# A change to a kernel

A Trainium2 kernel in raw Bass. Each change is traced through the code before it is run; then its result is given, and at the end why.

## The inputs

From the reference program:

~~~python
kernel_name = 'mk_gnn_resnorm_d4_gnn_r16_31a1ea'
~~~

The reference program's inputs, by name, type and shape:

~~~text
x: float32 [3125, 64]
src: int32 [103125]
dst: int32 [103125]
edge_attr_16: float32 [103125, 16]
edge_type_16: int32 [103125]
edge_type_4: int32 [103125]
edge_weight1: float32 [103125, 1]
L0_gnn_We: float32 [16, 64]
L0_gnn_be: float32 [64]
L0_gnn_W1: float32 [64, 64]
L0_gnn_b1: float32 [64]
L0_gnn_W2: float32 [64, 64]
L0_gnn_b2: float32 [64]
L1_gnn_We1: float32 [64, 128]
L1_gnn_as_e1: float32 [8, 16]
L1_gnn_ad_e1: float32 [8, 16]
L1_gnn_b_e1: float32 [128]
L1_gnn_bn1_g: float32 [128]
L1_gnn_bn1_b: float32 [128]
L1_gnn_We2: float32 [128, 256]
L1_gnn_as_e2: float32 [8, 32]
L1_gnn_ad_e2: float32 [8, 32]
L1_gnn_b_e2: float32 [32]
L1_gnn_Wd1: float32 [32, 128]
L1_gnn_as_d1: float32 [8, 16]
L1_gnn_ad_d1: float32 [8, 16]
L1_gnn_b_d1: float32 [128]
L1_gnn_bn2_g: float32 [128]
L1_gnn_bn2_b: float32 [128]
L1_gnn_Wd2: float32 [128, 512]
L1_gnn_as_d2: float32 [8, 64]
L1_gnn_ad_d2: float32 [8, 64]
L1_gnn_b_d2: float32 [64]
L2_gnn_W: float32 [4, 64, 64]
L2_gnn_b: float32 [4, 64]
L2_gnn_w_ih: float32 [192, 64]
L2_gnn_w_hh: float32 [192, 64]
L2_gnn_b_ih: float32 [192]
L2_gnn_b_hh: float32 [192]
L3_gnn_weight: float32 [16, 64, 64]
~~~

## The kernel

This version passes the check below. Parts that the changes do not touch are left out, as marked.

~~~python
from contextlib import ExitStack
import concourse.bass as bass
from concourse import mybir
ALU = mybir.AluOpType
ACT = mybir.ActivationFunctionType
AX = mybir.AxisListType.X
# ... lines 7 to 23 stand in the diff
CHUNKS = [(0, 4), (4, 4), (8, 4), (12, 1)]
NC_ = len(CHUNKS)
SW = 128 * NS
KG = 16
GR = [(c, min(KG, NT - c)) for c in range(0, NT, KG)]
NGR = len(GR)
SPL = 4064
class Sig:
    def __init__(self, sem, step=1):
        self.sem, self.step, self.sent, self.taken = sem, step, 0, 0
    def one(self):
        self.sent += self.step
        return self.sem, self.step
    def now(self):
        return self.sem, self.sent
# ... lines 39 to 41 left out
def build(nc, I, out):
    with ExitStack() as ctx:
# ... lines 44 to 47 left out
        def sig(name):
            return Sig(ctx.enter_context(nc.semaphore(name)))
        def dsig(name):
            return Sig(ctx.enter_context(nc.semaphore(name)), 16)
        def dram(name, shape, dt=F32):
            return nc.dram_tensor(name, shape, dt).ap()
        ps = [ctx.enter_context(nc.psum_tensor(f"ps{i}", [128, 512], F32)) for i in range(8)]
        V, A, T = sig("dve_done"), sig("act_done"), sig("pe_done")
        t2v, t2a, a2v = sig("pe_for_dve"), sig("pe_for_act"), sig("act_for_dve")
        const = sig("pool_consts")
        ident = sb("ident", [128, 128])
        iota = sb("iota", [128, 128])
        ones = sb("ones", [1, 128])
        srcT = sb("srcT_s", [128, NT], I32)
        dstT = sb("dstT_s", [128, NT], I32)
        rel = sb("rel", [128, NT])
        ns = sb("ns", [SP, SL])
        dst0 = sb("dst0", [128, 7], I32)
        start = sb("start", [128, NB], I32)
# ... lines 67 to 70 left out
        arena = pool[:, NP + 1600:NP + 1600 + 18716]
        ACC = sb("ACC", [128, 5 * SPL])
        acc4 = ACC[:, 0:4 * ACW].rearrange("p (i n) -> p i n", i=4)
        acc = acc4[:, 0, :]
        wsT = sb("wsT", [128, NTP])
        sdn = sb("sdn", [128, NB, 8])
        gates = acc4[:, 1, 0:1536]
        idx16 = acc4[:, 1, 1536:1536 + NT].bitcast(I32)
        ew = acc4[:, 1, 1536 + NT:1536 + 2 * NT]
# ... lines 80 to 83 left out
        endT = sb("endT", [128, NT])
# ... lines 85 to 89 left out
        node = sb("node", [128, NB], I32)
        relS = small[:, 208:240]
        winS = aux[0:1, 100:132].bitcast(I32)
        rel2, pidx, win2 = pool[:, 21830:21830 + NS2], pool[:, 21860:21861], pool[0:1, 21870:21870 + NS2].bitcast(I32)
        first2, low = aux[:, 0:NB].bitcast(I32), aux[:, NB:2 * NB].bitcast(I32)
        fpair = aux[:, 50:100].rearrange("p (b k) -> p b k", k=2)
        ne = arena[0:SP, 9000:9000 + SL]
        dstS = arena[0:SP, 0:SL + 2].bitcast(I32)
        srcS = arena[0:SP, 4000:4000 + SL].bitcast(I32)
        brow = arena[0:1, 2000:2000 + NT]
        cb = arena[0:SP, 3000:3016]
        ws = arena[0:SP, 8000:8000 + SL]
# ... lines 102 to 122 stand in the diff
        counted_ready, odd_ready = sig("counts_ready"), sig("odd_counts_ready")
        lists, srcs_in, next_in = dsig("lists_in"), dsig("srcS_in"), dsig("next_in")
        srcT_in = dsig("srcT_in")
        seg_d = dram("seg_d", (NGR, 128, 129))
        slot_d = dram("slot_d", (1, 4352))
        zeroed = dsig("edge_d_zeroed")
        mark = {}
        def barrier():
            for e in (v, a, t, g, s):
                for x in (V, A, T):
                    if x.sent:
                        e.wait_ge(*x.now())
# ... lines 135 to 139 left out
        HALVES = ((0, 403), (403, NT))
# ... lines 141 to 168 left out
        def vector_prep():
            v.memset(ones[:, :], 1.0).then_inc(*V.one())
            v.memset(onec[:, :], 1.0).then_inc(*V.one())
            v.memset(ACC[:, 0:8 * SL], 0.0).then_inc(*V.one())
            v.memset(ACC[:, 8 * SL:8 * SL + 8 * NTP], -BIG).then_inc(*V.one())
# ... lines 174 to 178 left out
            v.tensor_scalar(dst0[:, :], dst0[:, :], 0.0, float(N), ALU.max, ALU.min).then_inc(*V.one())
            v.tensor_tensor(out=ns[:, :], in0=dstS[:, 1:SL + 1], in1=dstS[:, 0:SL], op=ALU.is_equal).then_inc(*V.one())
            v.tensor_tensor(out=ne[:, :], in0=dstS[:, 1:SL + 1], in1=dstS[:, 2:SL + 2], op=ALU.is_equal).then_inc(*V.one())
            v.tensor_scalar(dstT[:, :], dstT[:, :], 0.0, float(N), ALU.max, ALU.min).then_inc(*V.one())
            v.wait_ge(*V.now())
            v.tensor_copy(brow, dstT[0:1, :]).then_inc(*V.one())
            mark["brow"] = V.now()
            v.wait_ge(*t2v.next())
            for i, (lo, hi) in enumerate(HALVES):
                v.tensor_tensor(out=rel[:, lo:hi], in0=dstT[:, lo:hi], in1=ps[i][:, 0:hi - lo],
# ... lines 189 to 192 left out
            for k in range(2):
                v.tensor_copy(cb[:, 8 * k:8 * k + 8], cfl[:, k:k + 1].to_broadcast([SP, 8])).then_inc(*V.one())
# ... lines 195 to 198 left out
            v.tensor_tensor(out=sf, in0=srcS, in1=dstS[:, 1:SL + 1], op=ALU.is_equal).then_inc(*V.one())
# ... lines 200 to 221 left out
            v.tensor_tensor(out=endT[:, :], in0=dstT[:, :], in1=endT[:, :].bitcast(I32),
# ... lines 223 to 225 left out
        def vector_keys():
# ... lines 227 to 234 left out
            v.scalar_tensor_tensor(out=keyT, in0=srcT[:, :], scalar=4.0, in1=et4, op0=ALU.mult,
                                   op1=ALU.add).then_inc(*V.one())
            v.wait_ge(*V.now())
            v.tensor_scalar(dlow[:, 0:NT], dstT[:, :], 511, None, ALU.bitwise_and).then_inc(*V.one())
            v.wait_ge(*V.now())
            v.scalar_tensor_tensor(out=keyT, in0=dlow[:, 0:NT], scalar=12800.0, in1=keyT, op0=ALU.mult,
                                   op1=ALU.add).then_inc(*V.one())
            v.tensor_scalar(cidx, srcT[:, :], 7, 2, ALU.logical_shift_right, ALU.logical_shift_left).then_inc(*V.one())
            v.wait_ge(*V.now())
            v.tensor_tensor(out=cidx, in0=cidx, in1=et4, op=ALU.bitwise_or).then_inc(*V.one())
            v.tensor_scalar(ctmp, srcT[:, :], 127, 7, ALU.bitwise_and, ALU.logical_shift_left).then_inc(*V.one())
            v.wait_ge(*V.now())
# ... lines 247 to 253 stand in the diff
            v.tensor_scalar(ctmp, ctil, 127, None, ALU.bitwise_and).then_inc(*V.one())
            v.tensor_scalar(ctil, ctil, 7, 21, ALU.logical_shift_right, ALU.logical_shift_left).then_inc(*V.one())
            v.wait_ge(*V.now())
            v.tensor_tensor(out=cidx, in0=cidx, in1=ctmp, op=ALU.bitwise_or).then_inc(*V.one())
            v.wait_ge(*V.now())
            v.tensor_tensor(out=cidx, in0=cidx, in1=ctil, op=ALU.bitwise_or).then_inc(*V.one())
            v.memset(zero, 0.0).then_inc(*V.one())
            mark["cidx"] = V.now()
        def sync_keys():
            s.dma_start(et4, I["et4T"][:, :]).then_inc(*types_in.one())
            s.dma_start(et4S, I["et4S"][:, :]).then_inc(*types_in.one())
            s.wait_ge(*mark["keys"])
# ... lines 266 to 287 stand in the diff
            b, n = j % 2, min(SG, NGR - SG * j)
            v.wait_ge(dseg_in[b].sem, 16 * (j // 2 + 1))
            if j >= 2:
                v.wait_ge(fseg_out[b].sem, 16 * (j // 2))
            flags = fseg[b][:, 0:n, 0:128]
            v.tensor_tensor(out=flags, in0=dseg[b][:, 0:n, 1:129], in1=dseg[b][:, 0:n, 0:128],
                            op=ALU.is_equal).then_inc(*V.one())
            v.wait_ge(*V.now())
            v.tensor_scalar(flags, flags, -1.0, BIG, ALU.add, ALU.mult).then_inc(*V.one())
            mark["seg", j] = V.now()
        def sync_segments(j):
            if j < NSG:
# ... lines 300 to 302 left out
                s.dma_start(dseg[j % 2][:, 0:n, :],
                            I["dstR"][SG * j:SG * j + n].rearrange("g p c -> p g c")).then_inc(*dseg_in[j % 2].one())
            if 0 <= j - 2 < NSG:
                o = SG * (j - 2)
                n = min(SG, NGR - o)
                s.wait_ge(*mark["seg", j - 2])
                s.dma_start(seg_d[o:o + n].rearrange("g p c -> p g c"),
                            fseg[j % 2][:, 0:n, :]).then_inc(*fseg_out[j % 2].one())
        def sync_multiplicity(gi):
            p = gi // 2
            if gi == 0:
                s.wait_ge(*key_out.now())
                s.wait_ge(*flag0.now())
                s.wait_ge(*mark["cidx"])
# ... lines 317 to 323 stand in the diff
                                zero.unsqueeze(1).to_broadcast([128, 8, 1600])).then_inc(*filled.one())
        def tensor_prep():
            t.wait_ge(*const.now())
            t.wait_ge(*mark["brow"])
            for i, (lo, hi) in enumerate(HALVES):
                mm = t.matmul(ps[i][:, 0:hi - lo], ones[0:1, 0:128], brow[:, lo:hi], start=True, stop=True)
            mm.then_inc(*t2v.one())
            t.wait_ge(*mark["cb"])
            for k in range(2):
                mm = t.transpose(ps[2][0:8, SP * k:SP * (k + 1)], cb[:, 8 * k:8 * k + 8], ident[0:SP, 0:SP])
            mm.then_inc(*t2v.one())
# ... lines 335 to 346 left out
        def gpsimd_prep():
            g.memset(ident[:, :], 0.0).then_inc(*const.one())
            g.iota(iota[:, :], [[1, 128]], base=0, channel_multiplier=0,
                   allow_small_or_imprecise_dtypes=True).then_inc(*const.one())
            g.wait_ge(*const.now())
            g.affine_select(out=ident[:, :], in_=ident[:, :], compare_op=ALU.not_equal, fill=1.0,
                            base=0, pattern=[[-1, 128]], channel_multiplier=1).then_inc(*const.one())
            g.iota(ctil, [[1, NT]], base=0, channel_multiplier=0).then_inc(*const.one())
            g.iota(node[:, :], [[128, NB]], base=0, channel_multiplier=1).then_inc(*const.one())
        def sync_prep():
            s.dma_start(srcT[:, :], I["srcT"][:, :]).then_inc(*srcT_in.one())
            s.dma_start(dstT[:, :], I["dstT"][:, :]).then_inc(*lists.one())
            s.dma_start(cst[:, :], I["cst"][:, :]).then_inc(*lists.one())
            s.dma_start(dst0[:, :], I["dst0"][:, :]).then_inc(*lists.one())
            s.dma_start(dstS, I["dstS"][:, :]).then_inc(*lists.one())
            s.dma_start(xn[:, :, :], I["x"].rearrange("(b p) f -> p b f", p=128)).then_inc(*lists.one())
            s.dma_start(xT[0:D, :], I["xT"][:, :]).then_inc(*lists.one())
            s.dma_start(srcS, I["srcS"][:, :]).then_inc(*srcs_in.one())
            s.dma_start(endT[:, :].bitcast(I32), I["dstN"][:, :]).then_inc(*next_in.one())
            s.wait_ge(*mark["zeros"])
            s.dma_start(edge_d.rearrange("(p j) h -> p (j h)", p=128),
                        ACC[:, 8 * SL:8 * SL + NTP * 8]).then_inc(*zeroed.one())
# ... lines 369 to 374 left out
        def vector_windows(gi):
            s0 = gi * K // 4 * 4
            n = min(16, NT - s0)
            _, vals = nc.values_load_multi_w_load_instructions(
                dstT[0:1, s0:s0 + n], engines=[mybir.EngineType.DVE], min_val=0, max_val=N,
                skip_runtime_bounds_check_because="dstT is clamped to 0..N when it is loaded")
            return vals[gi * K - s0:gi * K - s0 + K]
# ... lines 382 to 394 left out
        def gpsimd_gather(table, idx, gb, arrived, read, per, free=0, ready=None):
            nb = len(gb)
            for gi in range(NG):
# ... lines 398 to 402 left out
                for k in range(K):
                    c = gi * K + k
# ... lines 405 to 407 left out
        def vector_onehot(gi, oh, o, count):
# ... lines 409 to 411 left out
            v.tensor_tensor(out=oh[b], in0=count.unsqueeze(1).to_broadcast([128, K, 128]),
                            in1=rel[:, gi * K:(gi + 1) * K].unsqueeze(2).to_broadcast([128, K, 128]),
                            op=ALU.is_equal).then_inc(*o["oh"].one())
# ... lines 415 to 424 left out
        def pass_buffers(F, n):
            gb = [x.rearrange("p (k f) -> p k f", f=F) for x in (
                *(ACC[:, 16000 + K * F * j:16000 + K * F * (j + 1)] for j in range(n)),
                arena[:, 0:K * F], arena[:, K * F:2 * K * F])]
            o0 = 2 * K * F
            oh = [arena[:, o0 + j * K * 128:o0 + (j + 1) * K * 128].rearrange("p (k f) -> p k f", f=128)
                  for j in range(2)]
            return gb, oh
        def pass_signals(name, gb):
            return ({"mm": sig(f"mm_{name}"), "oh": sig(f"oh_{name}"), "msg": sig(f"msg_{name}")},
                    sig(f"added_{name}"), [dsig(f"gathered{j}_{name}") for j in range(len(gb))])
        def vector_layernorm():
            sq = arena[:, 0:NB * D].rearrange("p (b f) -> p b f", f=D)
            mu, var, rs = small[:, 0:NB], small[:, 32:32 + NB], small[:, 64:64 + NB]
            def br(x):
                return x.unsqueeze(2).to_broadcast([128, NB, D])
# ... lines 441 to 499 left out
        w0 = dsig("w0_in")
        ea_in = [dsig("ea0_in"), dsig("ea1_in")]
        eam = sig("l0_before_relu")
        o_m = 2 * K * 64 + 2 * K * 128
        mb = [arena[:, o_m + j * K * 65:o_m + (j + 1) * K * 65].rearrange("p (k f) -> p k f", f=65) for j in range(2)]
        o_e = o_m + 2 * K * 65
        ea = [arena[:, o_e + j * 256:o_e + (j + 1) * 256] for j in range(2)]
# ... lines 507 to 511 left out
        def vector_l0():
# ... lines 513 to 515 left out
            for j in range(2):
                v.memset(mb[j][:, :, 64:65], 1.0).then_inc(*V.one())
                v.memset(fseg[j][:, :, 128:129], 0.0).then_inc(*V.one())
            v.tensor_copy(count0, iota[:, :]).then_inc(*V.one())
            v.memset(unit0, 1.0).then_inc(*V.one())
# ... lines 521 to 523 left out
            v.tensor_tensor(out=xn[:, :, :], in0=xn[:, :, :], in1=b2.unsqueeze(1).to_broadcast([128, NB, D]),
                            op=ALU.add).then_inc(*V.one())
            for gi in range(NG):
                vector_onehot(gi, oh0, o_l0, count0)
# ... lines 528 to 541 left out
        def tensor_l0():
            t.wait_ge(*w0.now())
            for gi in range(NG):
# ... lines 545 to 549 left out
                t.wait_ge(arrived_l0[q].sem, 16 * K * (gi // GB0 + 1))
# ... lines 551 to 557 left out
        def sync_w0():
            s.dma_start(We7, I["L0_We7"][:, :]).then_inc(*w0.one())
            s.dma_start(W1, I["L0_gnn_W1"][:, :]).then_inc(*w0.one())
            s.dma_start(W2, I["L0_gnn_W2"][:, :]).then_inc(*w0.one())
            s.dma_start(b1, I["L0_gnn_b1"].unsqueeze(1)).then_inc(*w0.one())
            s.dma_start(b2, I["L0_gnn_b2"].partition_broadcast(128)).then_inc(*w0.one())
        def sync_l0():
            s.wait_ge(*mark["l0_ready"])
            s.wait_ge(*zeroed.now())
            for gi in range(NG):
# ... lines 568 to 570 left out
                s.dma_start(ea[b], I["ea7"][gi]).then_inc(*ea_in[b].one())
# ... lines 572 to 574 left out
        def gpsimd_l0():
            g.wait_ge(*srcT_in.now())
            gpsimd_gather(I["x"], srcT, gb0, arrived_l0, eam, 1, EARLY_GB, mark["l0_ready"])
# ... lines 578 to 584 left out
        gat_w = dsig("gat_w")
        def sync_weights(kin, C, W_in, as_in, ad_in):
            HC = 8 * C
            s.dma_start(wl[0:kin, 0:HC], W_in[:, :]).then_inc(*gat_w.one())
            for o, x in ((512, as_in), (1024, ad_in)):
                s.dma_start(wl[:, o:o + HC], x.rearrange("h c -> (h c)").partition_broadcast(128)).then_inc(*gat_w.one())
        def vector_l0_end():
            v.wait_ge(*added_l0.now())
            v.tensor_tensor_scan(out=cum, data0=one64.to_broadcast([1, NP]), data1=deg, initial=0.0, op0=ALU.mult,
# ... lines 594 to 601 left out
            v.tensor_scalar(first2[:, :], start[:, :], 7, None, ALU.logical_shift_right).then_inc(*V.one())
            v.tensor_copy(cval[:, ::2], cmul).then_inc(*counted_ready.one())
# ... lines 604 to 609 left out
            v.tensor_scalar(fpair[:, :, 1], low[:, :], 0.0, None, ALU.is_equal).then_inc(*V.one())
            v.scalar_tensor_tensor(out=start[:, :], in0=low[:, :], scalar=float(NTP), in1=first2[:, :], op0=ALU.mult,
# ... lines 612 to 646 left out
        def scatter_counts(c0, c1):
            for i in range(c0, c1):
                c = 2 * i if i < NT // 2 else 2 * i - NT + 1
                if i == NT // 2:
                    g.wait_ge(*counted.now())
                    g.wait_ge(*odd_ready.now())
                g.indirect_dma_start(
                    out=cnt_d, out_offset=bass.IndirectOffsetOnAxis(ap=cidx[:, c:c + 1], axis=0),
                    in_=cval[:, c:c + 1], in_offset=None).then_inc(*counted.one())
# ... lines 656 to 671 left out
        sync_weights(64, 16, I[L + "We1"], I[L + "as_e1"], I[L + "ad_e1"])
        barrier()
        packed, eT, mxT = sig("gat_packed"), sig("gat_eT"), sig("gat_maxT")
        logit, prob, wready = sig("gat_logit"), sig("gat_prob"), sig("gat_weighted")
        tile_mm, tile_oh, tile_out = sig("gat_tile_mm"), sig("gat_tile_oh"), sig("gat_tile_out")
        lists_g = [dsig("gat_lists0"), dsig("gat_lists1")]
        gat_d, gat_sc, gat_b = (dsig(f"gat_{x}") for x in ("dd", "sc", "bias"))
        ini_in, ini_out, ini_back = dsig("gat_ini_in"), dsig("gat_ini_out"), dsig("gat_ini_back")
        tab = dsig("gat_table")
        gat_g = [dsig(f"gat_rows{j}") for j in range(3)]
        bn_in = dsig("bn_in")
        flag_in, slot_out = dsig("flag_in"), dsig("slot_out")
        scale_mm, scaled, turned, turn_out = sig("gat_scale_mm"), sig("gat_scaled"), sig("gat_turned"), sig("gat_turn_out")
        slot_hot, slot_mm, slot_add = sig("gat_slot_hot"), sig("gat_slot_mm"), sig("gat_slot_add")
        A5 = ACC[:, :].rearrange("p (i n) -> p i n", i=5)
        CHS = [(c, min(512, SW - c)) for c in range(0, SW, 512)]
        nsum = pool[:, 16300:16300 + ACW]
        frs, grs, nrow = (ACC[0:1, SPL * j:SPL * (j + 1)] for j in (2, 3, 4))
        QS, CS = 16, SW // 16
# ... lines 691 to 700 stand in the diff
            s.wait_ge(flagged.sem, 16 * NB)
            s.wait_ge(*zeroed.now())
            s.dma_start(frs, flag_d[0:SPL, 0:1].rearrange("s o -> o s")).then_inc(*flag_in.one())
# ... lines 704 to 710 stand in the diff
                s.dma_start(row_d, nrow).then_inc(*slot_out.one())
            elif gi == 18:
                s.wait_ge(*slot_out.now())
                s.dma_start(relS[:, 0:NS], row_d[0, 0:SW].rearrange("(b p) -> p b", p=128)).then_inc(*rel_in.one())
                firsts = row_d[0, 0:SW].rearrange("(b c) -> b c", c=128)[:, 0]
                s.dma_start(first_s, firsts.partition_broadcast(128)).then_inc(*rel_in.one())
                by_seg = slot_d[0, 0:SW].rearrange("(q c) -> q c", q=QS).unsqueeze(0).to_broadcast([8, QS, CS])
                s.dma_start(neg[:, 0:CS], by_seg).then_inc(*neg_in.one())
                ends = slot_d[0, CS:CS + SW].rearrange("(q c) -> q c", q=QS)[:, 0:1].unsqueeze(0).to_broadcast([8, QS, 1])
                s.dma_start(neg[:, CS:CS + 1], ends).then_inc(*neg_in.one())
        def vector_slot_map(gi):
            if gi == 3:
                v.wait_ge(flag_in.sem, 32)
                v.tensor_tensor_scan(out=nrow, data0=onec[0:1, 0:1].to_broadcast([1, SPL]), data1=frs, initial=-1.0,
# ... lines 725 to 727 left out
                                op=ALU.add).then_inc(*V.one())
            elif gi == 7:
                v.wait_ge(*V.now())
                v.tensor_copy(winS[:, 0:NS], nrow[:, 0:SW].rearrange("o (b c) -> o b c", c=128)[:, :, 0]).then_inc(*V.one())
                v.tensor_scalar(grs, frs, -BIG, None, ALU.mult).then_inc(*V.one())
                mark["slot_first"] = V.now()
            elif gi == 24:
                v.wait_ge(rel_in.sem, 32)
                v.tensor_tensor(out=relS[:, 0:NS], in0=relS[:, 0:NS], in1=first_s, op=ALU.subtract).then_inc(*V.one())
        KT = 2 * KG
        odd_row = [ACC[:, 2 * SPL + 128 * KT * j:2 * SPL + 128 * KT * (j + 1)] for j in range(2)]
# ... lines 739 to 752 stand in the diff
            v.memset(odd_unit, 1.0).then_inc(*V.one())
            v.tensor_scalar(odd_low, dstT[:, :], 511, None, ALU.bitwise_and).then_inc(*V.one())
            v.wait_ge(odd_type_in.sem, 16)
            v.scalar_tensor_tensor(out=odd_key, in0=srcT[:, :], scalar=4.0, in1=odd_type, op0=ALU.mult,
                                   op1=ALU.add).then_inc(*V.one())
            v.wait_ge(*V.now())
            v.scalar_tensor_tensor(out=odd_key, in0=odd_low, scalar=12800.0, in1=odd_key, op0=ALU.mult,
                                   op1=ALU.add).then_inc(*V.one())
            v.wait_ge(*V.now())
        def vector_odd_counts(gi):
# ... lines 763 to 792 stand in the diff
                                       op1=ALU.subtract).then_inc(*V.one())
                v.tensor_tensor(out=rel2, in0=upto0, in1=upto, op=ALU.subtract).then_inc(*V.one())
                v.wait_ge(*V.now())
                v.tensor_scalar(rel2, rel2, pidx, None, ALU.add).then_inc(*V.one())
        PLANES = {16: (72, 2, 64), 32: (100, 3, 64), 64: (106, 5, 96)}
        BK = (0, 1, 2, 3, 5, 6, 7)
        STORES = ((0, 8), (8, 8), (16, 8), (24, 1))
        def gat(name, kin, C, dst, following, bn):
            HC = 8 * C
            RW = HC + 8
            M, NPL, MX = PLANES[C]
# ... lines 804 to 811 left out
            ht = dram(name + "_h", (NP, RW))
            dtb = dram(name + "_d", (NP, 8))
            hb = arena[:, 0:NB * RW].rearrange("p (b f) -> p b f", f=RW)
            pr = arena[0:kin, NB * RW:NB * RW + HC]
            wa = arena[0:kin, NB * RW + HC:NB * RW + HC + 16]
# ... lines 817 to 821 left out
            ini_d = dram(name + "_ini", (896, 8))
            sdt_d = edge_d.rearrange("(e q) h -> e (q h)", e=128)
            layer = "abcd".index(name)
            p0, p1 = EARLY + GAP * layer, NT - GAP - LATE
# ... lines 826 to 850 left out
            def vector_table():
# ... lines 852 to 871 left out
                v.memset(ACC[:, 0:NPL * SPL], 0.0).then_inc(*V.one())
# ... lines 873 to 878 left out
                v.tensor_copy(count, iota[:, :]).then_inc(*V.one())
# ... lines 880 to 935 left out
            count, wp = ps[7][:, 0:128], ps[7][:, 128:256]
# ... lines 937 to 949 left out
            def vector_edge_onehot(c, n):
# ... lines 951 to 953 left out
                v.tensor_tensor(out=ohr[:, k:k + n, :], in0=count.unsqueeze(1).to_broadcast([128, n, 128]),
                                in1=rel[:, c:c + n].unsqueeze(2).to_broadcast([128, n, 128]),
                                op=ALU.is_equal).then_inc(*tile_oh.one())
# ... lines 957 to 982 left out
            def vector_edge_weights(gi):
# ... lines 984 to 987 left out
                v.tensor_tensor(out=wk, in0=pC[:, 0:8 * n].rearrange("p (k h) -> p k h", h=8),
                                in1=wsT[:, c:c + n].unsqueeze(2).to_broadcast([128, n, 8]), op=ALU.mult).then_inc(*V.one())
                v.tensor_tensor(out=rows[:, :, mxc:mxc + 8],
                                in0=mC[:, 0:8 * n].rearrange("p (k h) -> p k h", h=8),
                                in1=endT[:, c:c + n].unsqueeze(2).to_broadcast([128, n, 8]), op=ALU.mult)
                v.wait_ge(*V.now())
                v.tensor_copy(rows[:, :, 0:8], wk)
                for c1, m in halves(gi):
                    j = c1 - c
                    for q in range(j, j + m, PIECE):
                        n_ = min(PIECE, j + m - q)
                        gv = rows[:, q:q + n_, 8:RW].rearrange("p k (h c) -> p k h c", h=8)
                        product = v.tensor_tensor(out=gv, in0=gv,
                                                  in1=wk[:, q:q + n_, :].unsqueeze(3).to_broadcast([128, n_, 8, C]),
# ... lines 1002 to 1006 left out
                vector_edge_onehot(*hs[0])
                vector_edge_logits(gi)
                if len(hs) > 1:
                    vector_edge_onehot(*hs[1])
            def vector_pass():
                vector_edge_prepare(0)
                if layer == 2:
                    vector_odd_keys()
                for gi in range(NGR):
                    vector_edge_weights(gi)
                    if gi + 1 < NGR:
# ... lines 1018 to 1024 stand in the diff
                b, (c, n) = gi % 2, GR[gi]
                e = et[0:8 * n, b, :]
                a.wait_ge(logit.sem, lg0 + gi + 1)
                a.activation(e, e, ACT.Exp).then_inc(*prob.one())
            def planes(tile):
                st, k = tile // S, tile % S
                if C == 16:
                    return [ps[2 * (st % R) + k // 2][0:M, 256 * (k % 2):256 * (k % 2) + 256]]
                if C == 32:
                    return [ps[2 * (st % R) + k][0:M, 0:384]]
                return [ps[2 * (st % R) + k][0:M, 0:512], ps[4 + st % R][0:M, 128 * k:128 * k + 128]]
            def scalar_slots(tile, reg):
                last = tile % S == S - 1 or tile == NT - 1
# ... lines 1038 to 1052 left out
            def scalar_pass():
                a.wait_ge(*mark["sums_zero"])
                scalar_exp(0)
                for gi in range(NGR):
                    c, n = GR[gi]
                    _, regs = nc.values_load_multi_w_load_instructions(
                        dstT[0:1, c:c + n], engines=[mybir.EngineType.Activation], min_val=0, max_val=N,
                        skip_runtime_bounds_check_because="dstT is clamped to 0..N when it is loaded")
# ... lines 1061 to 1077 left out
            def tensor_tile(tile):
# ... lines 1079 to 1087 left out
                if tile % S == S - 1 or tile == NT - 1:
                    mm.then_inc(*tile_mm.one())
            def tensor_pass():
                tensor_turn_scores(0)
                tensor_turn_back(0)
                for gi in range(NGR):
                    c, n = GR[gi]
                    if TURN < 0 and gi + 1 < NGR:
                        tensor_turn_scores(gi + 1)
                    for k in range(n):
                        tensor_tile(c + k)
                        if k == TURN and gi + 1 < NGR:
                            tensor_turn_scores(gi + 1)
                        if k == BACK and gi + 1 < NGR:
                            tensor_turn_back(gi + 1)
# ... lines 1103 to 1109 stand in the diff
                        if c >= RT and c % S == 0:
                            g.wait_ge(tile_mm.sem, tm0 + set_of(c - RT))
                        g.indirect_dma_start(
                            out=gbr[:, c % RT, 0:RW], out_offset=None, in_=ht,
                            in_offset=bass.IndirectOffsetOnAxis(ap=srcT[:, c:c + 1], axis=0)).then_inc(*gat_g[gi % 3].one())
                        if layer == 3:
                            scatter_counts(p0 + (p1 - p0) * c // NT, p0 + (p1 - p0) * (c + 1) // NT)
                s0 = p0 if layer < 3 else p1
                scatter_counts(s0, s0 + TAIL_)
                g.wait_ge(*tile_out.now())
                scatter_counts(s0 + TAIL_, s0 + TAIL_ + BESIDE)
            def gpsimd_merge():
# ... lines 1122 to 1125 left out
                scatter_counts(s0 + NS, s0 + NS + AFTER if layer < 3 else NT)
# ... lines 1127 to 1183 left out
            def vector_wholes():
                v.memset(nsum[:, :], 0.0).then_inc(*V.one())
                v.tensor_scalar(con, neg, 0.0, None, ALU.is_equal).then_inc(*V.one())
# ... lines 1187 to 1189 left out
                v.tensor_scalar(whole[:, 2:4], whole[:, 0:2], 0.0, None, ALU.is_equal).then_inc(*V.one())
# ... lines 1191 to 1258 left out
            def vector_merge():
                v.wait_ge(*V.now())
                for j in range(len(CHS) + 1):
# ... lines 1262 to 1268 left out
                    for b in blocks(j - 1):
                        if b >= 2:
                            v.wait_ge(slot_mm.sem, smm0 + b - 1)
                        v.tensor_tensor(out=shot[b % 2], in0=iota[:, :], in1=relS[:, b:b + 1].to_broadcast([128, 128]),
                                        op=ALU.is_equal).then_inc(*slot_hot.one())
# ... lines 1274 to 1386 left out
        gat("a", 64, 16, None, (128, 32, I[L + "We2"], I[L + "as_e2"], I[L + "ad_e2"]),
            (I[L + "b_e1"], I[L + "bn1_g"], I[L + "bn1_b"]))
        batchnorm()
        gat("b", 128, 32, (xT, I[L + "b_e2"]), (32, 16, I[L + "Wd1"], I[L + "as_d1"], I[L + "ad_d1"]), None)
        gat("c", 32, 16, None, (128, 64, I[L + "Wd2"], I[L + "as_d2"], I[L + "ad_d2"]),
            (I[L + "b_d1"], I[L + "bn2_g"], I[L + "bn2_b"]))
        batchnorm()
        gat("d", 128, 64, (xT, I[L + "b_d2"]), None, None)
# ... lines 1395 to 1398 left out
        idx_in, w2 = dsig("idx_in"), dsig("w2_in")
        for dst_, src_ in ((ew, "ewT"), (idx16, "et16T")):
            s.dma_start(dst_, I[src_][:, :]).then_inc(*idx_in.one())
        wc = wl[0:D + 1, 0:256]
        both, wzr, wnn = acc4[:, 0, :], wl[:, 256:384], wl[:, 384:512]
        bih, bhh, brz = wl[:, 512:515], wl[:, 515:518], wl[:, 518:520]
        w3, w3_in = wl[:, 520:1544], dsig("w3_in")
        r_, z_, n_ = (gates[:, 512 * j:512 * (j + 1)] for j in range(3))
        GATES = [(256 * i, 256) for i in range(11)] + [(2816, NP - 2816)]
        NCOL = len(GATES)
        table = arena[:, 0:9600].bitcast(BF16).rearrange("p (b t k f) -> p b t k f", t=4, k=3, f=D)
# ... lines 1410 to 1421 stand in the diff
            s.dma_start(wc[0:D, :], I["L2_W"][:, :]).then_inc(*w2.one())
            s.dma_start(wc[D:D + 1, :], I["L2_gnn_b"].rearrange("t e -> (t e)").unsqueeze(0)).then_inc(*w2.one())
            s.wait_ge(*mark["wnn"])
            for p0, x in ((0, "L2_wih"), (D, "L2_whh")):
                s.dma_start(wzr[p0:p0 + D, 0:D], I[x][:, D:2 * D]).then_inc(*w2.one())
                s.dma_start(wzr[p0:p0 + D, D:2 * D], I[x][:, 0:D]).then_inc(*w2.one())
                s.dma_start(wnn[p0:p0 + D, p0:p0 + D], I[x][:, 2 * D:3 * D]).then_inc(*w2.one())
                s.dma_start(bih[p0:p0 + D, :], I["L2_bih"][:, :]).then_inc(*w2.one())
                s.dma_start(bhh[p0:p0 + D, :], I["L2_bhh"][:, :]).then_inc(*w2.one())
        def vector_l2_zeros():
            v.memset(wnn, 0.0).then_inc(*V.one())
# ... lines 1433 to 1443 left out
        for p0 in (0, D):
            s.dma_start(w3[p0:p0 + D, :], I["L3_W"][:, :]).then_inc(*w3_in.one())
        vector_l2_prep()
        barrier()
        tb4 = [dsig(f"table_out{j}") for j in range(4)]
        def block_buffers(width):
            return [arena[:, j * width:(j + 1) * width] for j in range(4)]
        def bank_of(b, i, per):
            return 4 + (per * b + i) % 4
        def vector_block(b, width, per, base):
            hb, j = block_buffers(width), b % 4
            for i, c in enumerate(range(0, width, 512)):
                if (b + i) % 2:
                    v.wait_ge(*t2v.next())
                    if b >= 4:
                        v.wait_ge(tb4[j].sem, base[j] + 16 * (b // 4))
# ... lines 1460 to 1462 left out
        def scalar_block(b, width, per, base):
            hb, j = block_buffers(width), b % 4
            for i, c in enumerate(range(0, width, 512)):
                if not (b + i) % 2:
                    a.wait_ge(*t2a.next())
                    if b >= 4:
                        a.wait_ge(tb4[j].sem, base[j] + 16 * (b // 4))
# ... lines 1470 to 1485 left out
        gate2v, gate2a, state = sig("gate_pe_for_dve"), sig("gate_pe_for_act"), sig("state_copied")
# ... lines 1487 to 1522 left out
        def tensor_gate(stp, i):
            c, w = GATES[i]
            t.wait_ge(win_add.sem, NS2 * stp + min(2 * i + 1 + REACH, NS2))
# ... lines 1526 to 1530 left out
        def table_stage(tb, width, per):
            base = [x.sent for x in tb4]
            for b in range(NB):
                vector_block(b, width, per, base)
            for b in range(NB):
                scalar_block(b, width, per, base)
# ... lines 1537 to 1540 left out
        def vector_step_pass(o, added, oh):
# ... lines 1542 to 1545 left out
            count = ps[7][:, 0:128]
            v.tensor_copy(count, iota[:, :]).then_inc(*V.one())
            v.wait_ge(*V.now())
            mark["step_ready"] = V.now()
            for gi in range(NG):
                vector_onehot(gi, oh, o, count)
# ... lines 1552 to 1555 left out
        def scalar_step_pass(o, arrived, gb):
            a.wait_ge(*mark["step_ready"])
            nb = len(gb)
            for gi in range(NG):
                b = gi % nb
                a.wait_ge(arrived[b].sem, 16 * K * (gi // nb + 1))
                for k in range(K):
                    c = gi * K + k
# ... lines 1564 to 1581 left out
        row_mm, row_high, row_rest = sig("row_mm"), sig("row_high"), sig("row_rest")
        row_mid, row_low = sig("row_mid"), sig("row_low")
# ... lines 1584 to 1610 left out
        ORDER = [(0, 0), (1, 0), (0, 1), (1, 1)] + [(b, h) for b in range(2, NS2) for h in range(2)]
        PLACE = {x: i for i, x in enumerate(ORDER)}
        AHEAD, FREE = 8, 22
        def half_of(stp, b, h):
            return 2 * NS2 * stp + PLACE[b, h]
        def sync_counts(stp):
            if stp == 0:
                s.wait_ge(*counted.now())
            for b, h in ORDER:
# ... lines 1620 to 1622 left out
                s.dma_start(ring[u % NR],
                            cnt4[b][:, h * HALF * 128:(h + 1) * HALF * 128].rearrange(
                                "p (j c) -> p j c", c=128)).then_inc(*cnt_in[u % NR].one())
        def tensor_merge(stp, b):
            m = NS2 * stp + b
# ... lines 1628 to 1631 left out
        def tensor_counts(stp, b, sb_):
            m = NS2 * stp + b
            if sb_ == 0 and m >= 2:
                t.wait_ge(y_sum.sem, m - 1)
            for q in range(4):
# ... lines 1637 to 1641 left out
                mm = t.matmul(ps[b % 2][:, 0:192], ring[u % NR][:, i, :],
# ... lines 1643 to 1646 left out
        def tensor_step(stp):
# ... lines 1648 to 1651 left out
            for sb_ in range(NB + 3):
# ... lines 1653 to 1662 left out
                if stp and sb_ == 0:
                    tensor_merge(stp - 1, NS2 - 1)
# ... lines 1665 to 1667 left out
            for b in range(2, NS2):
                for sb_ in range(NB):
# ... lines 1670 to 1672 left out
                    if b == NS2 - 1 and not last and sb_ % 3 == 2 and sb_ // 3 < AHEAD:
# ... lines 1674 to 1676 left out
            if last:
                tensor_merge(stp, NS2 - 1)
                tensor_gate(stp, NCOL - 1)
        win_regs = {}
        def vector_window(stp, b):
            if b % 16 == 0:
                n = min(16, NS2 - b)
# ... lines 1684 to 1686 left out
            v.wait_ge(merge_mm.sem, NS2 * stp + b + 1)
# ... lines 1688 to 1691 left out
        def vector_hot(stp, b):
            m = NS2 * stp + b
            if m >= 2:
                v.wait_ge(merge_mm.sem, m - 1)
            v.tensor_tensor(out=hot[b % 2], in0=iota[:, :], in1=rel2[:, b:b + 1].to_broadcast([128, 128]),
                            op=ALU.is_equal).then_inc(*V.one())
# ... lines 1698 to 1706 left out
        def vector_step(stp):
# ... lines 1708 to 1711 left out
            else:
                vector_slot_sum(stp - 1, NS2 - 1)
            vector_rows(r0, AHEAD, AHEAD + 1)
            if stp:
                vector_window(stp - 1, NS2 - 1)
# ... lines 1717 to 1738 left out
            for b in range(2, NS2 - 1):
# ... lines 1740 to 1745 left out
            vector_hot(stp, NS2 - 1)
            if last:
                vector_gate_rn(stp, NCOL - 2)
                vector_gate_h(stp, NCOL - 2)
                vector_window(stp, NS2 - 2)
                vector_slot_sum(stp, NS2 - 1)
                vector_window(stp, NS2 - 1)
                vector_gate_rn(stp, NCOL - 1)
                vector_gate_h(stp, NCOL - 1)
            else:
# ... lines 1756 to 1760 left out
                vector_window(stp, NS2 - 2)
# ... lines 1762 to 1844 left out
        tb = dram("t3", (NP, 1024))
# ... lines 1846 to 1855 left out
        stored = dsig("stored")
# ... lines 1857 to 1860 left out
def kernel(**inputs):
# ... lines 1862 to 1869 left out
    def lay_t(v, fill=0):
        return pad(v, NT * 128, fill).reshape(NT, 128).T
# ... lines 1872 to 1875 left out
    nxt = rows[:NT, 2:].copy()
# ... lines 1877 to 1886 left out
    arr["dstT"] = lay_t(a["dst"], N)
# ... lines 1888 to 1896 left out
    ea = np.concatenate([pad(a["edge_attr_16"], NT * 128), np.ones((NT * 128, 1), np.float32)], axis=1)
    ea = ea.reshape(NG, K, 128, 17).transpose(0, 1, 3, 2)
# ... lines 1899 to 1922 left out
~~~

## The check

Each version is built for the chip and then run in the instruction-level simulator with its race detector on. The run must end, and the outputs must be finite and agree with the reference within bounds. A version can fail by a data race, a semaphore race, a deadlock, NaN or inf, wrong values, a read of memory that it has not written, or a refusal by the build. The simulator fills memory that was never written with NaN and refuses most reads of bytes that still belong to an earlier tile.

## Change 1, to the kernel above

~~~diff
--- before.py
+++ after.py
@@ -7,17 +7,20 @@
 F32 = mybir.dt.float32
 I32 = mybir.dt.int32
 BF16 = mybir.dt.bfloat16
+FP16 = mybir.dt.float16
 N, E, D = 3125, 103125, 64
 NB = 25
 NP = NB * 128
 ACW = NP + 128
 NS = 31
-NS2 = 28
+NS2 = 26
 HALF = 50
 NT = 806
 NTP = 812
+NQ = (NT + 3) // 4
 SP, SL = 116, 896
 K = 13
+KR = 2 * K + 2
 NG = NT // K
 BIG = 1.0e30
 CHP = [(c, min(512, NP - c)) for c in range(0, NP, 512)]
@@ -102,21 +105,21 @@
         sf, sa_, sb_ = (arena[0:SP, 5000 + SL * j:5000 + SL * (j + 1)] for j in range(3))
         wv = wsT[:, :].rearrange("p (q c) -> p c q", c=7)
         edge_d = dram("edge_d", (128 * NTP, 8))
-        cnt_d = dram("cnt_d", (NS2 << 21, 1), BF16)
+        cnt_d = dram("cnt_d", (NS2 << 21, 1), FP16)
         cnt4 = cnt_d.rearrange("(b p j c) o -> b p (j c o)", b=NS2, p=128, c=128)
         key_d = dram("key_d", (SP, SL))
         flag_d = dram("flag_d", (4096, 2))
         cidx = arena[:, 17500:17500 + NT].bitcast(I32)
         cmul = arena[:, 10816:10816 + NT // 2]
-        cval = arena[:, 18306:18306 + 403].bitcast(BF16)
+        cval = arena[:, 18306:18306 + 403].bitcast(FP16)
         keyT = arena[:, 10010:10010 + NT]
         et4 = arena[:, 11622:11622 + NT].bitcast(I32)
         ctmp = arena[:, 12428:12428 + NT].bitcast(I32)
         dlow = arena[:, 15750:15750 + SL].bitcast(I32)
         ctil = arena[:, 13234:13234 + NT].bitcast(I32)
         et4S = arena[0:SP, 14040:14040 + SL].bitcast(I32)
-        krow = [ACC[:, ACW * (1 + j):ACW * (1 + j) + 2 * K * 128] for j in range(2)]
-        zero = arena[:, 14950:15750].bitcast(BF16)
+        krow = [ACC[:, ACW + KR * 128 * j:ACW + KR * 128 * (j + 1)] for j in range(2)]
+        zero = arena[:, 14950:15750].bitcast(FP16)
         types_in, key_out = dsig("types_in"), dsig("key_out")
         krow_in = [dsig("krow0_in"), dsig("krow1_in")]
         filled, flag0, flagged, counted = dsig("cnt_filled"), dsig("flag_zeroed"), dsig("flagged"), dsig("counted")
@@ -247,7 +250,7 @@
             v.tensor_tensor(out=cidx, in0=cidx, in1=ctmp, op=ALU.bitwise_or).then_inc(*V.one())
             v.wait_ge(*V.now())
             v.tensor_scalar(cidx, cidx, 7, None, ALU.logical_shift_left).then_inc(*V.one())
-            v.tensor_scalar(ctil, ctil, 1, None, ALU.logical_shift_right).then_inc(*V.one())
+            v.tensor_scalar(ctil, ctil, 2, None, ALU.logical_shift_right).then_inc(*V.one())
             v.wait_ge(*V.now())
             v.tensor_tensor(out=ctil, in0=ctil, in1=dstT[:, :], op=ALU.add).then_inc(*V.one())
             v.wait_ge(*V.now())
@@ -266,22 +269,28 @@
             s.dma_start(key_d, sf).then_inc(*key_out.one())
             s.wait_ge(*mark["zeros"])
             s.dma_start(flag_d.rearrange("(p j) o -> p (j o)", p=128), ACC[:, 4096:4160]).then_inc(*flag0.one())
-        count0, unit0 = ps[5][:, 0:128], ps[5][:, 128:384]
+        count0, unit0 = ps[5][:, 0:128], ps[5][:, 128:129]
+        S0 = ACW + 2 * KR * 128
+        spare0 = [ACC[:, S0 + 2080 + 512 * j:S0 + 2080 + 512 * (j + 1)] for j in range(4)]
+        def first_key(p):
+            return 2 * K * p // 4 * 4
         def vector_multiplicity(gi):
             p = gi // 2
             if gi % 2 == 0:
                 v.wait_ge(krow_in[p % 2].sem, 16 * (p // 2 + 1))
+            v.wait_ge(*V.now())
             for c in range(gi * K + gi * K % 2, (gi + 1) * K, 2):
-                q = c // 2 - p * K
-                row = krow[p % 2][:, 256 * q:256 * q + 256]
-                count = v.scalar_tensor_tensor(out=row, in0=row, scalar=keyT[:, c:c + 1], in1=unit0, op0=ALU.is_equal,
-                                               op1=ALU.mult, accum_out=cmul[:, c // 2:c // 2 + 1])
+                q = c // 4 * 4 - first_key(p)
+                row = krow[p % 2][:, 128 * q:128 * q + 512]
+                hits = row if c % 4 else spare0[c // 4 % 4]
+                count = v.scalar_tensor_tensor(out=hits, in0=row, scalar=keyT[:, c:c + 1], in1=unit0.to_broadcast([128, 512]),
+                                               op0=ALU.is_equal, op1=ALU.mult, accum_out=cmul[:, c // 2:c // 2 + 1])
             count.then_inc(*V.one())
             mark["cmul", gi] = V.now()
         SG, NSG = 4, (NGR + 3) // 4
-        dseg = [ACC[:, 3 * ACW + 520 * j:3 * ACW + 520 * (j + 1)].rearrange("p (g c) -> p g c", c=130).bitcast(I32)
+        dseg = [ACC[:, S0 + 520 * j:S0 + 520 * (j + 1)].rearrange("p (g c) -> p g c", c=130).bitcast(I32)
                 for j in range(2)]
-        fseg = [ACC[:, 3 * ACW + 1040 + 516 * j:3 * ACW + 1040 + 516 * (j + 1)].rearrange("p (g c) -> p g c", c=129)
+        fseg = [ACC[:, S0 + 1040 + 516 * j:S0 + 1040 + 516 * (j + 1)].rearrange("p (g c) -> p g c", c=129)
                 for j in range(2)]
         dseg_in, fseg_out = [dsig("dseg0_in"), dsig("dseg1_in")], [dsig("fseg0_out"), dsig("fseg1_out")]
         def vector_segments(j):
@@ -317,7 +326,7 @@
             if gi % 2 == 0:
                 if p >= 2:
                     s.wait_ge(*mark["cmul", 2 * p - 3])
-                row = key_d.rearrange("p j -> (p j)")[gi * K * 128:(gi + 2) * K * 128]
+                row = key_d.rearrange("p j -> (p j)")[128 * first_key(p):128 * (first_key(p) + KR)]
                 s.dma_start(krow[p % 2], row.partition_broadcast(128)).then_inc(*krow_in[p % 2].one())
                 if p < NS2:
                     s.dma_start(cnt4[p][:, 0:2 * HALF * 128].rearrange("p (r c) -> p r c", r=8),
@@ -691,10 +700,10 @@
         neg = pool[:, 22045:22045 + CS + 1]
         first_s, row_d = pool[:, 13000:13000 + NS], dram("row_d", (1, SPL))
         neg_in, rel_in = dsig("neg_in"), dsig("rel_in")
-        pair_dst, pair_no = pool[:, 13100:13100 + NT].bitcast(I32), pool[:, 13910:13910 + NT // 2].bitcast(I32)
-        pair_s, passed = pool[:, 14320:14320 + NT // 2], pool[:, 14730:14730 + NT // 2]
+        quad_dst, quad_no = pool[:, 13100:13100 + NT].bitcast(I32), pool[:, 13910:13910 + NQ].bitcast(I32)
+        quad_s, passed = pool[:, 14320:14320 + NQ], pool[:, 14730:14730 + NQ]
         upto, upto0 = pool[:, 15140:15140 + NS2], pool[:, 15170:15170 + NS2]
-        pair_in, pair_nos = dsig("pair_first_in"), sig("pair_numbers")
+        quad_in, quad_nos = dsig("quad_first_in"), sig("quad_numbers")
         part_in, share_out = dsig("slot_parts_in"), dsig("shares_out")
         ends_mm, carry_mm, carried = sig("slot_ends"), sig("slot_carries_mm"), sig("slot_carries")
         def sync_slot_map():
@@ -704,7 +713,7 @@
             s.dma_start(grs, flag_d[0:SPL, 1:2].rearrange("s o -> o s")).then_inc(*flag_in.one())
         def sync_slot_rows(gi):
             if gi == 0:
-                s.dma_start(pair_dst, I["dstT"][0, :].partition_broadcast(128)).then_inc(*pair_in.one())
+                s.dma_start(quad_dst, I["dstT"][0, :].partition_broadcast(128)).then_inc(*quad_in.one())
             elif gi == 10:
                 s.wait_ge(*mark["slot_first"])
                 s.dma_start(slot_d[0:1, 0:SPL], grs).then_inc(*slot_out.one())
@@ -739,14 +748,15 @@
         o_k = 2 * SPL + 256 * KT
         odd_key, odd_low = ACC[:, o_k:o_k + NT], ACC[:, o_k + 2 * NT:o_k + 3 * NT].bitcast(I32)
         odd_type, odd_mul = ACC[:, o_k + NT:o_k + 2 * NT].bitcast(I32), ACC[:, o_k + 3 * NT:o_k + 3 * NT + NT // 2]
-        odd_unit = ps[7][:, 256:512]
+        odd_unit = ps[7][:, 256:257]
+        spare1 = [pool[:, 13000 + 512 * j:13000 + 512 * (j + 1)] for j in range(4)]
         odd_type_in, odd_in = dsig("odd_types_in"), [dsig("odd_keys0_in"), dsig("odd_keys1_in")]
         def sync_odd_keys(j):
             if j == 0:
                 s.dma_start(odd_type, I["et4T"][:, :]).then_inc(*odd_type_in.one())
             if j >= 2:
                 s.wait_ge(*mark["odd", j - 2])
-            n = min(KT, NT - KT * j)
+            n = min(KT, NTP - KT * j)
             row = key_d.rearrange("p j -> (p j)")[128 * KT * j:128 * (KT * j + n)]
             s.dma_start(odd_row[j % 2][:, 0:128 * n], row.partition_broadcast(128)).then_inc(*odd_in[j % 2].one())
         def vector_odd_keys():
@@ -763,30 +773,33 @@
             j, (c0, n) = gi // 2, GR[gi]
             if gi % 2 == 0:
                 v.wait_ge(odd_in[j % 2].sem, 16 * (j // 2 + 1))
+            v.wait_ge(*V.now())
             for c in range(c0 + 1, c0 + n, 2):
-                row = odd_row[j % 2][:, 128 * (c - 1 - KT * j):128 * (c + 1 - KT * j)]
-                count = v.scalar_tensor_tensor(out=row, in0=row, scalar=odd_key[:, c:c + 1], in1=odd_unit, op0=ALU.is_equal,
-                                               op1=ALU.mult, accum_out=odd_mul[:, c // 2:c // 2 + 1])
+                q = c // 4 * 4 - KT * j
+                row = odd_row[j % 2][:, 128 * q:128 * q + 512]
+                hits = row if c % 4 == 3 else spare1[c // 4 % 4]
+                count = v.scalar_tensor_tensor(out=hits, in0=row, scalar=odd_key[:, c:c + 1], in1=odd_unit.to_broadcast([128, 512]),
+                                               op0=ALU.is_equal, op1=ALU.mult, accum_out=odd_mul[:, c // 2:c // 2 + 1])
             count.then_inc(*V.one())
             mark["odd", j] = V.now()
             if gi == NGR - 1:
                 v.wait_ge(*V.now())
                 v.tensor_copy(cval[:, 1::2], odd_mul).then_inc(*odd_ready.one())
-        def vector_pair_slots(gi):
+        def vector_quad_slots(gi):
             b = gi - 10
             if gi == 8:
                 v.wait_ge(*V.now())
                 v.scalar_tensor_tensor(out=passed[:, 0:128], in0=ident[:, :], scalar=1.0, in1=iota[:, :], op0=ALU.mult,
                                        op1=ALU.mult, accum_out=pidx).then_inc(*V.one())
             elif gi == 9:
-                v.wait_ge(pair_in.sem, 16)
-                v.wait_ge(pair_nos.sem, 1)
-                v.tensor_tensor(out=pair_s, in0=pair_dst[:, ::2], in1=pair_no, op=ALU.add).then_inc(*V.one())
+                v.wait_ge(quad_in.sem, 16)
+                v.wait_ge(quad_nos.sem, 1)
+                v.tensor_tensor(out=quad_s, in0=quad_dst[:, ::4], in1=quad_no, op=ALU.add).then_inc(*V.one())
             elif 0 <= b < NS2:
                 for less, least, sums in ((0, pidx, upto), (1, onec[:, 0:1], upto0)):
                     v.wait_ge(*V.now())
-                    v.scalar_tensor_tensor(out=passed[:, 1:], in0=pair_s[:, 1:], scalar=float(less - 128 * b), in1=least.to_broadcast(
-                        [128, NT // 2 - 1]), op0=ALU.add, op1=ALU.is_le, accum_out=sums[:, b:b + 1]).then_inc(*V.one())
+                    v.scalar_tensor_tensor(out=passed[:, 1:], in0=quad_s[:, 1:], scalar=float(less - 128 * b), in1=least.to_broadcast(
+                        [128, NQ - 1]), op0=ALU.add, op1=ALU.is_le, accum_out=sums[:, b:b + 1]).then_inc(*V.one())
             elif b == NS2:
                 v.wait_ge(*V.now())
                 v.scalar_tensor_tensor(out=win2, in0=iota[0:1, 0:NS2], scalar=128.0, in1=upto0[0:1, :], op0=ALU.mult,
@@ -1018,7 +1031,7 @@
                         vector_edge_prepare(gi + 1)
                     if layer == 0:
                         vector_slot_map(gi)
-                        vector_pair_slots(gi)
+                        vector_quad_slots(gi)
                     if layer == 2:
                         vector_odd_counts(gi)
             def scalar_exp(gi):
@@ -1103,7 +1116,7 @@
             def gpsimd_pass():
                 g.wait_ge(*tab.now())
                 if layer == 0:
-                    g.iota(pair_no, [[1, NT // 2]], base=0, channel_multiplier=0).then_inc(*pair_nos.one())
+                    g.iota(quad_no, [[1, NQ]], base=0, channel_multiplier=0).then_inc(*quad_nos.one())
                 for gi in range(NGR):
                     c0, n = GR[gi]
                     for c in range(c0, c0 + n):
@@ -1410,12 +1423,12 @@
         rest = [arena[:, 9600 + 256 * j:9856 + 256 * j] for j in range(2)]
         hot = [arena[:, 10112 + 128 * j:10240 + 128 * j] for j in range(2)]
         ysum = [arena[:, 10368 + 64 * j:10432 + 64 * j] for j in range(2)]
-        ring = [x.bitcast(BF16).rearrange("p (j c) -> p j c", c=128) for x in (
+        ring = [x.bitcast(FP16).rearrange("p (j c) -> p j c", c=128) for x in (
             arena[:, 10550:13750], arena[:, 13750:16950], *(
                 ACC[:, 2 * ACW + 3200 * j:2 * ACW + 3200 * (j + 1)] for j in range(4)))]
         NR = len(ring)
         cnt_in = [dsig(f"cnt{j}_in") for j in range(NR)]
-        REACH = (NT // 2 + 126) // 128 + 1
+        REACH = (NQ + 126) // 128 + 1
         GATE_AT = {2 * i + 1 + REACH: i for i in range(NCOL - 1)}
         half_mm, y_sum, merge_mm, win_add = sig("half_mm"), sig("slot_sum"), sig("merge_mm"), sig("window_add")
         def sync_l2_prep():
~~~

### Trace

1. The diff in order:
- Constants: `FP16` added, `NS2` 28 to 26, `NQ` = 809//4 = 202, `KR` = 28.
- `cnt_d`, `cval`, `zero` become FP16. `krow` becomes two buffers of 3584 columns from ACC column 3328.
- `ctil` is shifted right by 2, not 1.
- `unit0` shrinks to one PSUM column. `spare0` and `first_key` are new. `vector_multiplicity` compares 512 keys. `dseg`/`fseg` move to `S0`.
- `sync_multiplicity` loads `KR` key columns from `first_key(p)`.
- Pair names become quad names, of which `quad_no`, `quad_s` and `passed` have length `NQ`.
- `odd_unit` shrinks, `spare1` is new, `sync_odd_keys` bounds by `NTP`, and `vector_odd_counts` compares 512 keys.
- `vector_quad_slots`, the iota, `ring` in FP16, and `REACH` change.

2. Does the slot numbering fit 26 blocks? A slot is `dst + c//4`. The largest is 3125 + 805//4 = 3125 + 201 = 3326, and 26*128 = 3328. The block is at most 25, so the scatter index stays below `NS2 << 21`. Edges are sorted by destination, so distinct (dst, quad) pairs give distinct sums. Closed.

3. Key rows. `first_key(p)` = 26p//4*4 gives 0, 24, 52, ..., 780 for p = 0, 1, 2, ..., 30. The last load covers columns 780 to 807 of `key_d`, which holds 116*896/128 = 812 columns. `s.dma_start(key_d, sf)` writes the whole of it, and `s.wait_ge(*key_out.now())` precedes the first load. Columns 806 and 807 are therefore written.

4. Indices in `vector_multiplicity`:
- gi=0: c = 0,2,...,12 gives q = 0,0,4,4,8,8,12.
- gi=1: c = 14..24 gives q = 12..24, and 24+4 = 28 = `KR`.
- gi=2: c=26 gives 24-24 = 0, in the other buffer.
- gi=61: c = 794..804, and c=804 gives 804-780 = 24, ending at 28.

Every row lies inside its buffer.

5. Does an in-place result spoil a later comparison? Each full quad has two even tiles. The first (c%4 == 0) writes to `spare0`; the second (c%4 == 2) writes over `row`. For c=12 and c=14 the read comes first and the overwrite in the next gi, after a wait. For c=24 and c=26 the two use separate copies. Inside one gi, c=0 reads and c=2 overwrites with no wait between. This is write after read on the Vector engine. The Trainium skill says that queue is strict FIFO; the stale cases it lists are read-after-write. `v.tensor_scalar(ctmp, ctil, 127, ...)` followed by a write of `ctil` has the same form. Likely closed on that precedent: in both pairs the later instruction itself reads the view that it overwrites.

6. Spare reuse. gi=0 uses spares 0,1,2,3. gi=1 has c=16,20,24 and uses 0,1,2. gi=2 has 28,32,36 and uses 3,0,1. No spare repeats inside a gi. The new `v.wait_ge(*V.now())` waits for the last count of the previous gi. All of `V` is raised by earlier Vector instructions, so that wait cannot hang. It also covers the `unit0` memset.

7. ACC space:
- `krow` 3328..10496.
- `S0` = 3328+7168 = 10496; `dseg` 10496..11536.
- `fseg` 11536..12568.
- `spare0` 12576..14624.
- Gather buffers start at 16000, and the accumulator plane is 0..3328.

The -BIG fill at 7168..13664 is read by the `edge_d` DMA. `sync_l0` has `s.wait_ge(*zeroed.now())` before its loop, and the first Vector count waits for `krow_in`, which follows from that. The `fseg` memsets at the start of `vector_l0` lay inside that fill before (11024..12056) and still do. Their guarding lines 513 to 515 are left out. The `flag_d` source 4096..4160 lies in `krow[0]` and is covered by `flag0`.

8. Operand legality. In `in1=unit0.to_broadcast([128, 512])` one input is PSUM with a zero step, the other SBUF. That keeps to at most one PSUM tensor input. The output is SBUF fp32, 512 wide, matching `row`.

9. Odd tiles. `odd_row` holds 32*128 columns. For j=25, n = 812-800 = 12. gi=50 has c = 801,803,805, giving q = 0,0,4, so columns 0..1023 of 1536 loaded. In general q is at most 28, so the end is 32. The old bound of 6 would have left c=805 short; `NTP` supplies 8. Spares in one gi are 0,1,2,3, and the new wait separates gi. `mark["odd", j]` still covers the last read and in-place write.

10. Is `spare1` free in layer 2? It is pool 13000..15048, over `first_s` and the quad buffers. Their reads end in layer 0: `first_s` at gi=24, the quad ones by gi=36. `rel2` and `win2` at 21830 and above survive. Layer c has C=16 like layer a, so its head buffers end near arena 3400+144, while `spare1` begins at arena 8200. Layer a already used this range during its pass, for the pair buffers. The gather ring placement is left out.

11. Quad slot map. `quad_dst[:, ::4]` has 202 entries, equal to `NQ`, and `quad_no` is 0..201. `passed[:, 0:128]` fits in 202, and `passed[:, 1:]` has 201 against `NQ - 1`. The count of q≥1 with dst_q + q ≤ s is the quad of slot s, so s minus it is the destination. Blocks run at gi 10..35 and the finish at gi=36, below 51.

12. `REACH` = 328//128+1 = 3. Gate i, for i up to 10, needs destinations below 256(i+1). Their largest slot is 256i+255+201, in block 2i+3, so 2i+4 windows are needed. `min(2*i + 1 + REACH, NS2)` gives 2i+4. Block 2i+4 starts its window at 256i+512-201 or later, past the gate. `GATE_AT` keys are 4..24, so gate 10 falls at 24 = `NS2 - 2`, as 26 did with 28. Gate 11 needs 26 = `NS2`. The tail thus keeps its order. `FREE = 22` is a fixed number whose use is left out; if it is a block number, its relation to `NS2` has moved.

13. Types. A multiplicity can now reach 512. BF16 is exact only to 256, FP16 to 2048. `zero` is 800 words, or 1600 FP16, matching the fill. `ring` is FP16 against a BF16 `table` in the matmul. Both are two bytes wide. The Trainium skill does not say whether the two 16-bit types may be mixed. No printed line shows a refusal.

14. Padding keys use dst 3125, whose low nine bits differ from those of any nearby real destination in a 512-edge window. Extra columns 806..811 can only match other padding slots.

15. The forecast is a pass. The riskiest new access is the comparison of 512 keys with an in-place result: the separate spare for the first tile of each quad keeps the keys for the second, the wait on `V.now()` orders each gi after the gi before, and inside one gi it rests on step 5. What remains open is the mixed FP16/BF16 matmul and the unseen uses of ACC 12568..14624, of the pool range and of `FREE`.

Verdict before the run: it passes the check (chance of passing: 77 in 100).

### Result

The version passed the check. It also gave the right result on a Trainium2 chip.

## Why change 1 passed

A near version failed with a data race:

~~~text
RaceCondition: Single-core race (core 0)
WRITE(ACC) without proper synchronization with prior op WRITE(ACC) which is DVE instruction #76, but this WRITE is only synchronized with DVE instructions through #73.
[cut]
~~~

From that version to this one:

~~~diff
--- before.py
+++ after.py
@@ -272,5 +272,5 @@
         count0, unit0 = ps[5][:, 0:128], ps[5][:, 128:129]
         S0 = ACW + 2 * KR * 128
-        spare0 = [ACC[:, S0 + 2080 + 512 * j:S0 + 2080 + 512 * (j + 1)] for j in range(2)]
+        spare0 = [ACC[:, S0 + 2080 + 512 * j:S0 + 2080 + 512 * (j + 1)] for j in range(4)]
         def first_key(p):
             return 2 * K * p // 4 * 4
@@ -279,8 +279,9 @@
             if gi % 2 == 0:
                 v.wait_ge(krow_in[p % 2].sem, 16 * (p // 2 + 1))
+            v.wait_ge(*V.now())
             for c in range(gi * K + gi * K % 2, (gi + 1) * K, 2):
                 q = c // 4 * 4 - first_key(p)
                 row = krow[p % 2][:, 128 * q:128 * q + 512]
-                hits = row if c % 4 else spare0[c // 4 % 2]
+                hits = row if c % 4 else spare0[c // 4 % 4]
                 count = v.scalar_tensor_tensor(out=hits, in0=row, scalar=keyT[:, c:c + 1], in1=unit0.to_broadcast([128, 512]),
                                                op0=ALU.is_equal, op1=ALU.mult, accum_out=cmul[:, c // 2:c // 2 + 1])
@@ -749,5 +750,5 @@
         odd_type, odd_mul = ACC[:, o_k + NT:o_k + 2 * NT].bitcast(I32), ACC[:, o_k + 3 * NT:o_k + 3 * NT + NT // 2]
         odd_unit = ps[7][:, 256:257]
-        spare1 = [ACC[:, o_k + 3 * NT + NT // 2 + 512 * j:o_k + 3 * NT + NT // 2 + 512 * (j + 1)] for j in range(2)]
+        spare1 = [pool[:, 13000 + 512 * j:13000 + 512 * (j + 1)] for j in range(4)]
         odd_type_in, odd_in = dsig("odd_types_in"), [dsig("odd_keys0_in"), dsig("odd_keys1_in")]
         def sync_odd_keys(j):
@@ -773,8 +774,9 @@
             if gi % 2 == 0:
                 v.wait_ge(odd_in[j % 2].sem, 16 * (j // 2 + 1))
+            v.wait_ge(*V.now())
             for c in range(c0 + 1, c0 + n, 2):
                 q = c // 4 * 4 - KT * j
                 row = odd_row[j % 2][:, 128 * q:128 * q + 512]
-                hits = row if c % 4 == 3 else spare1[c // 4 % 2]
+                hits = row if c % 4 == 3 else spare1[c // 4 % 4]
                 count = v.scalar_tensor_tensor(out=hits, in0=row, scalar=odd_key[:, c:c + 1], in1=odd_unit.to_broadcast([128, 512]),
                                                op0=ALU.is_equal, op1=ALU.mult, accum_out=odd_mul[:, c // 2:c // 2 + 1])
~~~

The easiest break is the scratch output of the comparisons, written by Vector instructions with no wait between them. The near version had `spare0[c // 4 % 2]`. At gi=0, c=0 and c=8 both write `spare0[0]`, and c=4 and c=12 both write `spare0[1]`. Its message is a WRITE(ACC) against a prior WRITE(ACC), DVE #76, with synchronization only through #73. That fits such a reuse; likely c=0 and c=8, since the message does not name source lines. The near `spare1` was also a two-slot buffer in ACC with the same pattern (c=1 and c=9).

Here `spare0[c // 4 % 4]` gives slots 0,1,2,3 for c=0,4,8,12, so no slot repeats inside one gi. The added `v.wait_ge(*V.now())` orders each gi after the last count of the gi before, so c=16 may take slot 0 again. `spare1[c // 4 % 4]` and the same wait do this for c=1,5,9,13.

The rule comes from the message: two overlapping writes by Vector instructions need a wait or an explicit drain between them. The Trainium skill describes the Vector queue as strict FIFO, and `hits` is not read in the printed lines, so harm from the near version on a chip is doubtful; not run.

The trace in hindsight. Step 6 decided it: it listed the spare slots per gi and closed their reuse with the new wait; its slot lists recount correctly. Step 9 is false in "`NTP` supplies 8": the load at j=25 brings 812-800 = 12 tile columns, as that step's own n says; 8 is what c=805 needs. Step 5 argued only reads followed by overwrites; the write-after-write case is in step 6. Steps 7, 10 and 12 rested partly on left-out lines, and step 14 on unprinted padding. The result settles the mixed FP16/BF16 matmul, since the build accepted it and the values agreed, and shows no fault from the ACC range, the pool range or `FREE` in this run.

To carry over. When unread outputs of unsynchronized Vector instructions rotate through scratch slots, count the writes between two waits and check that no slot repeats among them, then that a wait precedes the first reuse.
